# Projection stage: whole-batch order of output matmuls, residual, statistics and the radix-4 transform on PE, ACT, DVE and Pool

A Trainium2 kernel in raw Bass, reviewed for correctness before it was run.

## The reference

~~~python
import numpy as np
import jax
import jax.numpy as jnp
def _softmax(x, axis=-1):
    return jax.nn.softmax(x, axis=axis)
def _gelu(x):
    return jax.nn.gelu(x, approximate=True)
def _silu(x):
    return jax.nn.silu(x)
def _sigmoid(x):
    return jax.nn.sigmoid(x)
def _layernorm(x, axis=-1, eps=1e-05):
    m = jnp.mean(x, axis=axis, keepdims=True)
    v = jnp.var(x, axis=axis, keepdims=True)
    return (x - m) / jnp.sqrt(v + eps)
def _scatter_add(tgt, idx, src, axis=0):
    return tgt.at[idx].add(src)
def _segment_sum(src, seg, n):
    return jax.ops.segment_sum(src, seg, n)
kernel_name = 'mk_adaln_d1_jaxref_r4_7dadcc'
def setup_inputs(seed: int=0):
    np.random.seed(seed)
    _w = jnp.asarray
    def _L0_attn_setup():
        import jax, jax.numpy as jnp
        import numpy as np
        import math
        B, T, H = (2, 512, 512)
        NH = 16
        HS = H // NH
        ROPE_BASE = 10000.0
        def apply_rope(x):
            hs = x.shape[-1]
            t = jnp.arange(x.shape[2], dtype=jnp.float32)
            inv_freq = 1.0 / ROPE_BASE ** (jnp.arange(0, hs, 2, dtype=jnp.float32) / hs)
            ang = t[:, None] * inv_freq[None, :]
            cos, sin = (jnp.cos(ang), jnp.sin(ang))
            x1, x2 = (x[..., 0::2], x[..., 1::2])
            out_even = x1 * cos - x2 * sin
            out_odd = x1 * sin + x2 * cos
            return jnp.stack([out_even, out_odd], axis=-1).reshape(x.shape)
        key = jax.random.key(seed)
        ks = jax.random.split(key, 9)
        s = 1.0 / math.sqrt(H)
        inp = {'x': jax.random.normal(ks[0], (B, T, H), dtype=jnp.float32)}
        for i, name in enumerate(['q', 'k', 'v', 'o']):
            inp[f'W{name}'] = jax.random.normal(ks[1 + i], (H, H), dtype=jnp.float32) * s
            inp[f'b{name}'] = jax.random.normal(ks[5 + i], (H,), dtype=jnp.float32) * 0.01
        return inp
    _L0_attn_in = _L0_attn_setup()
    def _L0_ffn_setup():
        import jax, jax.numpy as jnp
        import numpy as np
        HIDDEN = 512
        INTER = 2048
        SCALE = 64.0
        def fwht(x):
            orig_shape = x.shape
            n = orig_shape[-1]
            x = x.reshape(-1, n)
            h = 1
            while h < n:
                x = x.reshape(-1, n // (2 * h), 2, h)
                a, b = (x[:, :, 0, :], x[:, :, 1, :])
                x = jnp.stack([a + b, a - b], axis=2).reshape(-1, n)
                h *= 2
            return (x / jnp.sqrt(jnp.asarray(n, x.dtype))).reshape(orig_shape)
        key = jax.random.key(seed)
        ks = jax.random.split(key, 8)
        inp = jax.random.normal(ks[0], (4, 512, HIDDEN), dtype=jnp.float32)
        SU_ug = jnp.where(jax.random.bernoulli(ks[1], 0.5, (HIDDEN,)), 1.0, -1.0).astype(jnp.float32)
        SU_dp = jnp.where(jax.random.bernoulli(ks[2], 0.5, (INTER,)), 1.0, -1.0).astype(jnp.float32)
        Wscale_ug = jax.random.uniform(ks[3], (2 * INTER,), jnp.float32, 0.5, 1.5)
        Wscale_dp = jax.random.uniform(ks[4], (HIDDEN,), jnp.float32, 0.5, 1.5)
        W_up = jax.random.normal(ks[5], (INTER, HIDDEN), dtype=jnp.float32) * 0.02
        W_gate = jax.random.normal(ks[6], (INTER, HIDDEN), dtype=jnp.float32) * 0.02
        W_down = jax.random.normal(ks[7], (HIDDEN, INTER), dtype=jnp.float32) * 0.02
        return {'input': inp, 'SU_ug': SU_ug, 'SU_dp': SU_dp, 'Wscale_ug': Wscale_ug, 'Wscale_dp': Wscale_dp, 'W_up': W_up, 'W_gate': W_gate, 'W_down': W_down}
    _L0_ffn_in = _L0_ffn_setup()
    _L0_c = _w((lambda *s: np.random.randn(*s).astype(np.float32) * 0.05)(4, 512))
    _L0_wmod = _w((lambda *s: np.random.randn(*s).astype(np.float32) * 0.05)(512, 6 * 512) * 512 ** (-0.5))
    _d = {'L0_attn_x': _L0_attn_in['x'], 'L0_attn_Wq': _L0_attn_in['Wq'], 'L0_attn_bq': _L0_attn_in['bq'], 'L0_attn_Wk': _L0_attn_in['Wk'], 'L0_attn_bk': _L0_attn_in['bk'], 'L0_attn_Wv': _L0_attn_in['Wv'], 'L0_attn_bv': _L0_attn_in['bv'], 'L0_attn_Wo': _L0_attn_in['Wo'], 'L0_attn_bo': _L0_attn_in['bo'], 'L0_ffn_SU_ug': _L0_ffn_in['SU_ug'], 'L0_ffn_SU_dp': _L0_ffn_in['SU_dp'], 'L0_ffn_Wscale_ug': _L0_ffn_in['Wscale_ug'], 'L0_ffn_Wscale_dp': _L0_ffn_in['Wscale_dp'], 'L0_ffn_W_up': _L0_ffn_in['W_up'], 'L0_ffn_W_gate': _L0_ffn_in['W_gate'], 'L0_ffn_W_down': _L0_ffn_in['W_down'], 'L0_c': _L0_c, 'L0_wmod': _L0_wmod}
    _x0 = _d['L0_attn_x']
    _d['L0_attn_x'] = jax.random.normal(jax.random.fold_in(jax.random.key(seed), 1), (4, 512, 512), dtype=_x0.dtype)
    del _x0
    return _d
def reference(L0_attn_x, L0_attn_Wq, L0_attn_bq, L0_attn_Wk, L0_attn_bk, L0_attn_Wv, L0_attn_bv, L0_attn_Wo, L0_attn_bo, L0_ffn_SU_ug, L0_ffn_SU_dp, L0_ffn_Wscale_ug, L0_ffn_Wscale_dp, L0_ffn_W_up, L0_ffn_W_gate, L0_ffn_W_down, L0_c, L0_wmod):
    def _L0_attn_ref(x, Wq, bq, Wk, bk, Wv, bv, Wo, bo):
        import jax, jax.numpy as jnp
        import numpy as np
        import math
        B, T, H = (2, 512, 512)
        NH = 16
        HS = H // NH
        ROPE_BASE = 10000.0
        def apply_rope(x):
            hs = x.shape[-1]
            t = jnp.arange(x.shape[2], dtype=jnp.float32)
            inv_freq = 1.0 / ROPE_BASE ** (jnp.arange(0, hs, 2, dtype=jnp.float32) / hs)
            ang = t[:, None] * inv_freq[None, :]
            cos, sin = (jnp.cos(ang), jnp.sin(ang))
            x1, x2 = (x[..., 0::2], x[..., 1::2])
            out_even = x1 * cos - x2 * sin
            out_odd = x1 * sin + x2 * cos
            return jnp.stack([out_even, out_odd], axis=-1).reshape(x.shape)
        Bsz, Tl, h = x.shape
        q = (x @ Wq + bq).reshape(Bsz, Tl, NH, HS).transpose(0, 2, 1, 3)
        k = (x @ Wk + bk).reshape(Bsz, Tl, NH, HS).transpose(0, 2, 1, 3)
        v = (x @ Wv + bv).reshape(Bsz, Tl, NH, HS).transpose(0, 2, 1, 3)
        q = apply_rope(q)
        k = apply_rope(k)
        scale = 1.0 / math.sqrt(HS)
        attn = jnp.einsum('bhqd,bhkd->bhqk', q, k) * scale
        attn = jax.nn.softmax(attn, axis=-1)
        tril = jnp.tril(jnp.ones((Tl, Tl), dtype=attn.dtype))
        attn = attn * tril[None, None, :, :]
        out = jnp.einsum('bhqk,bhkd->bhqd', attn, v)
        o = out.transpose(0, 2, 1, 3).reshape(Bsz, Tl, h)
        return o @ Wo + bo
    def _L0_ffn_ref(input, SU_ug, SU_dp, Wscale_ug, Wscale_dp, W_up, W_gate, W_down):
        import jax, jax.numpy as jnp
        import numpy as np
        HIDDEN = 512
        INTER = 2048
        SCALE = 64.0
        def fwht(x):
            orig_shape = x.shape
            n = orig_shape[-1]
            x = x.reshape(-1, n)
            h = 1
            while h < n:
                x = x.reshape(-1, n // (2 * h), 2, h)
                a, b = (x[:, :, 0, :], x[:, :, 1, :])
                x = jnp.stack([a + b, a - b], axis=2).reshape(-1, n)
                h *= 2
            return (x / jnp.sqrt(jnp.asarray(n, x.dtype))).reshape(orig_shape)
        n = SU_ug.shape[0]
        x = input.reshape(-1, n)
        x = fwht(x * SU_ug) / SCALE
        x_up = x @ W_up.T * (Wscale_ug[:INTER] * SCALE)
        x_gate = x @ W_gate.T * (Wscale_ug[INTER:] * SCALE)
        x = jax.nn.silu(x_gate) * x_up
        x = fwht(x * SU_dp) / SCALE
        x = x @ W_down.T * (Wscale_dp * SCALE)
        return x.reshape(input.shape)
    x = L0_attn_x
    mod = (_silu(L0_c) @ L0_wmod).reshape(L0_c.shape[0], 6, 1, -1)
    sa, ca, ga, sb, cb, gb = (mod[:, 0], mod[:, 1], mod[:, 2], mod[:, 3], mod[:, 4], mod[:, 5])
    ga = (2 * (ga >= 0) - 1) * jnp.maximum(jnp.abs(ga), 0.25)
    gb = (2 * (gb >= 0) - 1) * jnp.maximum(jnp.abs(gb), 0.25)
    h = _layernorm(x, axis=-1) * (1 + ca) + sa
    x = x + ga * _L0_attn_ref(h, L0_attn_Wq, L0_attn_bq, L0_attn_Wk, L0_attn_bk, L0_attn_Wv, L0_attn_bv, L0_attn_Wo, L0_attn_bo)
    h = _layernorm(x, axis=-1) * (1 + cb) + sb
    x = x + gb * _L0_ffn_ref(h, L0_ffn_SU_ug, L0_ffn_SU_dp, L0_ffn_Wscale_ug, L0_ffn_Wscale_dp, L0_ffn_W_up, L0_ffn_W_gate, L0_ffn_W_down)
    return x
_drawn_inputs = setup_inputs
def setup_inputs(seed=0):
    import zlib
    import numpy as np
    out = dict(_drawn_inputs(seed))
    spreads = {}
    factors = {'L0_attn_Wq': 5.162,
     'L0_attn_bq': 8.0,
     'L0_attn_Wk': 5.137,
     'L0_attn_bk': 8.0,
     'L0_attn_Wv': 4.218,
     'L0_attn_bv': 8.0,
     'L0_attn_Wo': 4.186,
     'L0_attn_bo': 39.745,
     'L0_ffn_Wscale_ug': 5.067,
     'L0_ffn_Wscale_dp': 7.46}
    for name, (base, spread) in spreads.items():
        noise = np.random.default_rng([zlib.crc32(name.encode()), seed]).standard_normal(out[name].shape)
        drawn = base * np.exp(spread * noise) if base else spread * noise
        out[name] = jnp.asarray(drawn.astype(out[name].dtype))
    for name, factor in factors.items():
        out[name] = (out[name] * factor).astype(out[name].dtype)
    return out
~~~

## The kernel before

This version passed the check below.

Parts that the change does not touch are left out, as marked.

~~~python
from contextlib import ExitStack
import numpy as np
import concourse.bass as bass
from concourse import mybir
F32 = mybir.dt.float32
F32R = mybir.dt.float32r
ALU = mybir.AluOpType
ACT = mybir.ActivationFunctionType
AX = mybir.AxisListType
P = 128
B = 4
T = 512
H = 512
NT = T // P
KB = H // P
NH = 16
HS = H // NH
HG = P // HS
G = NH // HG
U = HG * NT
INTER = 2048
IB = INTER // P
NE = 8
EB = IB // NE
WEIGHT_STEPS = 4 * EB
EPS = 1e-5
SCORE_SCALE = float(np.float32(HS) ** -0.5)
ROPE_BASE = 10000.0
R_BQ, R_BK, R_BV, R_WUG, R_SUU, R_SUD, R_C, R_N = 0, 4, 8, 12, 44, 48, 64, 80
# ... lines 30 to 33 left out
def rope_tables():
# ... lines 35 to 39 left out
    return [np.ascontiguousarray(np.tile(a, (HG, 1))).astype(np.float32) for a in (c, s)]
# ... lines 41 to 45 left out
def build_program(nc, a, stop=4):
    ctx = ExitStack()
    def sem(name):
        return ctx.enter_context(nc.semaphore(name))
    def dram(name, shape):
        return nc.dram_tensor(name, shape, F32, kind="Internal").ap()
    with ctx:
# ... lines 53 to 56 left out
        def keep(name, shape, dt=F32):
            return ctx.enter_context(nc.sbuf_tensor(name, shape, dt))
# ... lines 59 to 64 left out
        bank = [ctx.enter_context(nc.psum_tensor(f"bank{i}", [P, 512], F32)) for i in range(8)]
# ... lines 66 to 87 left out
def stage_attention(nc, a, sem, bank, t):
    ctx = ExitStack()
    with ctx:
        def sb(name, shape, dt=F32):
            return ctx.enter_context(nc.sbuf_tensor(name, shape, dt))
# ... lines 93 to 125 left out
        NPT, NPB = len(pt_bank), 4
        s_of = [u % 3 for u in range(U - 1)] + [1]
        s_back = [next(d for d in range(1, U) if s_of[(u - d) % U] == s_of[u]) for u in range(U)]
        S_FREE = max(s_back)
# ... lines 130 to 146 left out
        SENT = 3 * HG * 16
        V_AT, Q_AT, K_AT, PARTS = 0, 8, 12, 3
        V_TURN = U - 1
        TURN, EVAC = 1, 2
        SUMS = (11, 2)
        R_AT = 3
        OUT_AT = SUMS[1] + NT + 1
        LT_GROUP, LT_AT = G - 2, 4
        STATS_AT, NORM_AT = (4, 8, 9, 10), (14, 15, 16, 17)
        MOD_GROUP, MOD_COPY, MOD_AT = G - 1, 4, 8
        FLY_LEVELS, FLY_PIECES = 4, 4
        FLY_AT = range(0, 3 * FLY_LEVELS * FLY_PIECES, 3)
        ROTATE = OUT_AT + 1
# ... lines 160 to 186 left out
        TR_FINAL = tr_use(last_b, MOD_GROUP, "mod", True) + 1
# ... lines 188 to 391 left out
        def _(act):
# ... lines 393 to 395 left out
            act.sem_inc(s["tr_free"], 1)
            def split_hi(w):
                act.wait_ge(s[f"w_loaded{w}"], 16)
                nc.scalar.activation(w_hi[w][:], w_raw[w], ACT.Copy).then_inc(s["w_split_hi"], 1)
# ... lines 400 to 405 left out
            nc.scalar.activation(silu_c[:, :, 0:B], s_bank[0][:, R_C:R_N].rearrange("p (b k) -> p k b", b=B),
                                 ACT.Silu).then_inc(s["silu_done"], 1)
            split_hi(0)
            act.wait_ge(s["mod_psum"], 1)
            for n in range(2):
# ... lines 411 to 442 left out
            for kb in range(KB):
                evac_norm(0, kb, kb)
            split_hi(1)
            split_hi(2)
            act.wait_ge(s["bias_scaled"], 1)
            evac_qk(0, 0, 0)
# ... lines 449 to 700 left out
                if not last and g == LT_GROUP - 1 and u == STATS_AT[-1] + 2:
                    power(b + 1)
            def tail(u):
                if u < EVAC:
                    mask(B * G * U + u - EVAC, u - EVAC + U)
            on_loop(pool, step, tail)
def weight_step(nc, t, j, out):
    if j < 2 * EB:
        which, ib = divmod(j, EB)
        for kb in range(KB):
            ins = nc.tensor.transpose(out[:, kb * P:(kb + 1) * P], t["raw_ug"][:, which, ib, kb * P:(kb + 1) * P],
                                      t["ident"][:])
    elif j % 2 == 0:
        ib = j // 2 - EB
        for ht in range(KB):
            ins = nc.tensor.transpose(out[:, ht * P:(ht + 1) * P], t["raw_dn"][:, ht, ib * P:(ib + 1) * P], t["ident"][:])
    else:
        ins = nc.tensor.matmul(out[:], t["had"][:], t["wd_t"][:], start=True, stop=True)
    return ins
def weight_parts(slot, j):
    if j < 2 * EB:
        which, ib = divmod(j, EB)
        return [w[:, which, :, ib * P:(ib + 1) * P] for w in slot[0:2]]
    return [w[:, j // 2 - EB, :] for w in slot[2:4]]
def weight_source(j, out):
    return out[:].rearrange("p (k n) -> p k n", k=KB) if j < 2 * EB else out[:]
def is_turned_down(j):
    return j >= 2 * EB and j % 2 == 0
def slice_rows(a, t):
    return (a["L0_ffn_W_up"].rearrange("(e i p) h -> e p i h", i=EB, p=P),
            a["L0_ffn_W_gate"].rearrange("(e i p) h -> e p i h", i=EB, p=P),
            t["wd_d"].rearrange("k p (e n) -> e p k n", n=EB * P))
def stage_project(nc, a, sem, bank, t):
    ctx = ExitStack()
    with ctx:
        def sb(name, shape, dt=F32):
            return ctx.enter_context(nc.sbuf_tensor(name, shape, dt))
        wo_hi = sb("wo_hi", [P, KB, H], F32R)
        wo_lo = sb("wo_lo", [P, KB, H], F32R)
        ot = (t["tile_a"][:], t["raw_ug"][:].rearrange("p a i n -> p (a i) n"))
        ot_hi = sb("ot_hi", [P, KB, T], F32R)
        ot_lo = sb("ot_lo", [P, KB, T], F32R)
        gates = sb("gates", [P, 2, 2, H])
        xs = sb("xs", [P, 3, NT, H])
        gated = sb("gated", [P, 2, H])
        xn = sb("xn", [P, NT, H])
        stats = sb("stats2", [P, NT, 6])
        mean_var = sb("mean_var2", [P, NT, 2])
        var_eps = sb("var_eps2", [P, NT])
        rstd = sb("rstd2", [P, NT])
        shift = sb("shift2", [P, NT])
        z = sb("z", [P, KB, T])
        z2 = t["tile_b"]
        wo_raw = z2
        gate_sign, gate_abs, gate, gate_out = (z[:, i, :] for i in range(4))
        mod_bias = xn[:, 0, :]
        y_bank, tr_bank, h_bank = bank[0:NT], bank[4:6], bank[6:8]
        prep_bank = y_bank[0:2]
        names = ("wo_hi_done wo_split ot_loaded0 ot_loaded1 gates_loaded x_loaded0 x_loaded1 x_loaded2 ot_hi_done ot_split y_psum "
                 "y_free x1_done x_biased stats_done aggr_done vareps_done rstd_done shift_done normed tr_psum tr_free "
                 "x1_stored0 x1_stored1 x1_stored2 x1_stored3 fly1 fly2 h_psum hi_done h_free "
                 "modc_psum modc_chain gate_chain bias_loaded gates_ready gates_stored ug_loaded dn_loaded "
                 "prep_psum prep_hi prep_lo wdt_done")
        s = {n: sem("c_" + n) for n in names.split()}
        block = ctx.enter_context(nc.Block())
        GA, SB, CB, GB = (slice(n * HS, n * HS + B) for n in range(4))
        x_by_batch = a["L0_attn_x"].rearrange("b (t p) h -> b p t h", p=P)
        attn_by_batch = t["attn_d"].rearrange("b g p t -> b p g t")
        rows_by_batch = t["mod_rows_d"].rearrange("i b h -> b i h")
        @block.sync
        def _(sp):
            up_rows, gate_rows, down_cols = slice_rows(a, t)
            def load_x(b):
                if b >= 3:
                    sp.wait_ge(s["normed"], (b - 2) * NT)
                    for tt in range(NT):
                        sp.wait_ge(s[f"x1_stored{tt}"], (b - 2) * 16)
                sp.dma_start(xs[:, b % 3, :, :], x_by_batch[b]).then_inc(s[f"x_loaded{b % 3}"], 16)
            def load_gates(b):
                sp.wait_ge(s["gates_stored"], 48)
                if b:
                    sp.wait_ge(s["gates_loaded"], b * 16)
                if b >= 2:
                    sp.wait_ge(s["x1_done"], (b - 1) * NT)
                sp.dma_start(gates[:, b % 2, :, :], rows_by_batch[b, 0:2].partition_broadcast(P)).then_inc(
                    s["gates_loaded"], 16)
            def load_ot(b):
                if b >= 2:
                    sp.wait_ge(s["ot_split"], (b - 1) * NT)
                sp.dma_start(ot[b % 2], attn_by_batch[b]).then_inc(s[f"ot_loaded{b % 2}"], 16)
            sp.dma_start(mod_bias[GA, :], a["L0_attn_bo"].partition_broadcast(B)).then_inc(s["bias_loaded"], 16)
            sp.dma_start(mod_bias[GB, :], a["L0_ffn_Wscale_dp"].partition_broadcast(B)).then_inc(s["bias_loaded"], 16)
            load_ot(1)
            load_x(0)
            sp.wait_ge(s["gates_ready"], 1)
            for i, (tile, rs) in enumerate(((gate, GA), (gate_out, GA), (gate_out, GB))):
                sp.dma_start(t["mod_rows_d"][i], tile[rs, :]).then_inc(s["gates_stored"], 16)
            load_gates(0)
            load_x(1)
            load_gates(1)
            load_ot(2)
            load_x(2)
            for b in range(B):
                for tt in range(NT):
                    sp.wait_ge(s["x1_done"], b * NT + tt + 1)
                    sp.dma_start(t["x1_d"][b, tt], xs[:, b % 3, tt, :]).then_inc(s[f"x1_stored{tt}"], 16)
                if b + 2 < B:
                    load_gates(b + 2)
                if b + 3 < B:
                    load_ot(b + 3)
                    load_x(b + 3)
                if b == 1:
                    sp.dma_start(t["raw_dn"][:], down_cols[0]).then_inc(s["dn_loaded"], 16)
                if b == 2:
                    sp.wait_ge(s["ot_split"], B * NT)
                    sp.dma_start(t["raw_ug"][:, 0, :, :], up_rows[0]).then_inc(s["ug_loaded"], 16)
                    sp.dma_start(t["raw_ug"][:, 1, :, :], gate_rows[0]).then_inc(s["ug_loaded"], 16)
            for tt in range(NT):
                sp.wait_ge(s[f"x1_stored{tt}"], B * 16)
        @block.tensor
        def _(pe):
            def output(b, tts):
                for tt in tts:
                    ts = slice(tt * P, (tt + 1) * P)
                    pe.wait_ge(s["ot_split"], b * NT + tt + 1)
                    if b:
                        pe.wait_ge(s["y_free"], (b - 1) * NT + tt + 1)
                    for kb in range(KB):
                        if b == 0 and tt == 0:
                            pe.wait_ge(s["wo_split"], kb + 1)
                        for n, (ot_, wo_) in enumerate(((ot_hi, wo_hi), (ot_lo, wo_hi), (ot_hi, wo_lo))):
                            ins = nc.tensor.matmul(y_bank[tt][:], ot_[:, kb, ts], wo_[:, kb, :],
                                                   start=kb == 0 and n == 0, stop=kb == KB - 1 and n == 2)
                    ins.then_inc(s["y_psum"], 1)
            def transposes(b):
                for kb in range(KB):
                    if b or kb >= 2:
                        pe.wait_ge(s["tr_free"], b * KB + kb - 1)
                    for tt in range(NT):
                        if kb == 0:
                            pe.wait_ge(s["normed"], b * NT + tt + 1)
                        ins = nc.tensor.transpose(tr_bank[kb % 2][:, tt * P:(tt + 1) * P],
                                                  xn[:, tt, kb * P:(kb + 1) * P], t["ident"][:])
                    ins.then_inc(s["tr_psum"], 1)
            def hadamard_128(b):
                pe.wait_ge(s["fly2"], b * 2 + 2)
                for kb in range(KB):
                    if b or kb >= 2:
                        pe.wait_ge(s["h_free"], b * KB + kb - 1)
                    nc.tensor.matmul(h_bank[kb % 2][:], t["had"][:], z[:, kb, :], start=True,
                                     stop=True).then_inc(s["h_psum"], 1)
            def weights(steps):
                pe.wait_ge(s["y_free"], (B - 1) * NT + len(prep_bank))
                for j in steps:
                    if j == 0:
                        pe.wait_ge(s["ug_loaded"], 32)
                    if j == 2 * EB:
                        pe.wait_ge(s["dn_loaded"], 16)
                    if j >= 2:
                        pe.wait_ge(s["prep_lo"], sum(not is_turned_down(i) for i in range(j - 1)))
                    if j > 2 * EB:
                        pe.wait_ge(s["wdt_done"], sum(is_turned_down(i) for i in range(j)))
                    weight_step(nc, t, j, prep_bank[j % 2]).then_inc(s["prep_psum"], 1)
            for n, rs in enumerate((SB, CB)):
                for kb in range(KB):
                    ins = nc.tensor.transpose(tr_bank[n][:, kb * B:(kb + 1) * B],
                                              t["mod_acc"][rs, kb * P:(kb + 1) * P], t["ident"][rs, rs])
                ins.then_inc(s["modc_psum"], 1)
            pe.wait_ge(s["modc_chain"], 2)
            output(0, range(NT))
            for b in range(B - 1):
                output(b + 1, range(0, 2))
                if b:
                    hadamard_128(b - 1)
                transposes(b)
                output(b + 1, range(2, NT))
            hadamard_128(B - 2)
            weights(range(0, 2))
            transposes(B - 1)
            weights(range(2, 6))
            hadamard_128(B - 1)
            weights(range(6, WEIGHT_STEPS))
        @block.scalar
        def _(act):
            def split_hi(b, tt):
                ts = slice(tt * P, (tt + 1) * P)
                if b and tt == 0:
                    act.wait_ge(s[f"ot_loaded{b % 2}"], (b + 1) // 2 * 16)
                if b:
                    act.wait_ge(s["y_psum"], (b - 1) * NT + tt + 1)
                nc.scalar.activation(ot_hi[:, :, ts], ot[b % 2][:, :, ts], ACT.Copy).then_inc(s["ot_hi_done"], 1)
            def normalize(b):
                act.wait_ge(s["shift_done"], b + 1)
                if b:
                    act.wait_ge(s["tr_psum"], b * KB)
                for tt in range(NT):
                    nc.scalar.activation(xn[:, tt, :], xs[:, b % 3, tt, :], ACT.Identity, bias=shift[:, tt:tt + 1],
                                         scale=rstd[:, tt:tt + 1]).then_inc(s["normed"], 1)
            def evacuate(b):
                if b:
                    act.wait_ge(s["h_psum"], b * KB)
                for kb in range(KB):
                    act.wait_ge(s["tr_psum"], b * KB + kb + 1)
                    nc.scalar.activation(z[:, kb, :], tr_bank[kb % 2][:], ACT.Identity,
                                         bias=t["modc"][:, 2, kb, b:b + 1],
                                         scale=t["modc"][:, 3, kb, b:b + 1]).then_inc(s["tr_free"], 1)
            def transform_hi(b):
                for kb in range(KB):
                    act.wait_ge(s["h_psum"], b * KB + kb + 1)
                    nc.scalar.activation(t["h2_hi"][:, kb, b * T:(b + 1) * T], h_bank[kb % 2][:],
                                         ACT.Copy).then_inc(s["hi_done"], 1)
            def weights(steps):
                for j in steps:
                    act.wait_ge(s["prep_psum"], j + 1)
                    if is_turned_down(j):
                        nc.scalar.activation(t["wd_t"][:], prep_bank[j % 2][:], ACT.Copy).then_inc(s["wdt_done"], 1)
                    else:
                        nc.scalar.activation(weight_parts(t["slot0"], j)[0], weight_source(j, prep_bank[j % 2]),
                                             ACT.Copy).then_inc(s["prep_hi"], 1)
            for kb in range(KB):
                nc.scalar.activation(wo_hi[:, kb, :], wo_raw[:, kb, :], ACT.Copy).then_inc(s["wo_hi_done"], 1)
                if kb == 0:
                    split_hi(0, 0)
            for tt in range(1, NT):
                split_hi(0, tt)
            for tt in range(NT):
                split_hi(1, tt)
            act.wait_ge(s["modc_chain"], 2 + 2 * KB)
            for b in range(B - 1):
                normalize(b)
                if b + 2 < B:
                    for tt in range(0, 2):
                        split_hi(b + 2, tt)
                if b:
                    transform_hi(b - 1)
                evacuate(b)
                if b + 2 < B:
                    for tt in range(2, NT):
                        split_hi(b + 2, tt)
            transform_hi(B - 2)
            weights(range(0, 2))
            normalize(B - 1)
            evacuate(B - 1)
            weights(range(2, 6))
            transform_hi(B - 1)
            weights(range(6, WEIGHT_STEPS))
        @block.vector
        def _(dve):
            def split_lo(b, tt):
                ts = slice(tt * P, (tt + 1) * P)
                dve.wait_ge(s["ot_hi_done"], b * NT + tt + 1)
                nc.vector.tensor_tensor(ot_lo[:, :, ts], ot[b % 2][:, :, ts], ot_hi[:, :, ts].bitcast(F32),
                                        ALU.subtract).then_inc(s["ot_split"], 1)
            def residual(b, tts):
                for tt in tts:
                    i = b * NT + tt
                    x1 = xs[:, b % 3, tt, :]
                    if tt == 0:
                        dve.wait_ge(s["gates_loaded"], (b + 1) * 16)
                    dve.wait_ge(s["y_psum"], i + 1)
                    nc.vector.tensor_tensor(gated[:, tt % 2, :], y_bank[tt][:], gates[:, b % 2, 0, :],
                                            ALU.mult).then_inc(s["y_free"], 1)
                    if b + 1 < B:
                        split_lo(b + 1, tt)
                    dve.wait_ge(s["y_free"], i + 1)
                    dve.wait_ge(s["x_biased"], i + 1)
                    nc.vector.tensor_tensor(x1, gated[:, tt % 2, :], x1, ALU.add).then_inc(s["x1_done"], 1)
                    dve.wait_ge(s["x1_done"], i + 1)
                    nc.vector.bn_stats(stats[:, tt, :], x1).then_inc(s["stats_done"], 1)
            def statistics(b):
                dve.wait_ge(s["stats_done"], (b + 1) * NT)
                for tt in range(NT):
                    nc.vector.bn_aggr(mean_var[:, tt, :], stats[:, tt, :]).then_inc(s["aggr_done"], 1)
                dve.wait_ge(s["aggr_done"], (b + 1) * NT)
                nc.vector.tensor_scalar(var_eps[:], mean_var[:, :, 1], EPS, None, ALU.add).then_inc(s["vareps_done"], 1)
                dve.wait_ge(s["rstd_done"], b + 1)
                nc.vector.scalar_tensor_tensor(out=shift[:], in0=mean_var[:, :, 0], scalar=-1.0, in1=rstd[:],
                                               op0=ALU.mult, op1=ALU.mult).then_inc(s["shift_done"], 1)
            def transform_4(b):
                dve.wait_ge(s["tr_free"], (b + 1) * KB)
                v = z[:].rearrange("p (m a) n -> p m a n", a=2)
                w = z2[:].rearrange("p (m a) n -> p m a n", a=2)
                nc.vector.tensor_tensor(w[:, :, 1, :], v[:, :, 0, :], v[:, :, 1, :], ALU.subtract).then_inc(s["fly1"], 1)
                dve.wait_ge(s["fly1"], b * 2 + 2)
                nc.vector.tensor_tensor(z[:, 2:4, :], z2[:, 0:2, :], z2[:, 2:4, :], ALU.subtract).then_inc(s["fly2"], 1)
            def weights(steps):
                for j in steps:
                    if not is_turned_down(j):
                        dve.wait_ge(s["prep_hi"], sum(not is_turned_down(i) for i in range(j + 1)))
                        hi, lo = weight_parts(t["slot0"], j)
                        nc.vector.tensor_tensor(lo, weight_source(j, prep_bank[j % 2]), hi.bitcast(F32),
                                                ALU.subtract).then_inc(s["prep_lo"], 1)
            def transform_lo(b):
                for kb in range(KB):
                    dve.wait_ge(s["hi_done"], b * KB + kb + 1)
                    cs = slice(b * T, (b + 1) * T)
                    nc.vector.tensor_tensor(t["h2_lo"][:, kb, cs], h_bank[kb % 2][:], t["h2_hi"][:, kb, cs].bitcast(F32),
                                            ALU.subtract).then_inc(s["h_free"], 1)
            for kb in range(KB):
                dve.wait_ge(s["wo_hi_done"], kb + 1)
                nc.vector.tensor_tensor(wo_lo[:, kb, :], wo_raw[:, kb, :], wo_hi[:, kb, :].bitcast(F32),
                                        ALU.subtract).then_inc(s["wo_split"], 1)
                if kb == 0:
                    split_lo(0, 0)
            for tt in range(1, NT):
                split_lo(0, tt)
            acc = t["mod_acc"]
            nc.vector.tensor_scalar(gate_sign, acc[:], 0.0, 2.0, ALU.is_ge, ALU.mult).then_inc(s["gate_chain"], 1)
            nc.vector.scalar_tensor_tensor(out=gate_abs, in0=acc[:], scalar=-1.0, in1=acc[:],
                                           op0=ALU.mult, op1=ALU.max).then_inc(s["gate_chain"], 1)
            dve.wait_ge(s["gate_chain"], 2)
            nc.vector.tensor_scalar(gate_abs, gate_abs, 0.25, None, ALU.max).then_inc(s["gate_chain"], 1)
            dve.wait_ge(s["gate_chain"], 3)
            nc.vector.scalar_tensor_tensor(out=gate, in0=gate_sign, scalar=-1.0, in1=gate_abs,
                                           op0=ALU.add, op1=ALU.mult).then_inc(s["gate_chain"], 1)
            dve.wait_ge(s["gate_chain"], 4)
            dve.wait_ge(s["bias_loaded"], 32)
            nc.vector.tensor_tensor(gate_out[GA, :], gate[GA, :], mod_bias[GA, :], ALU.mult).then_inc(s["gate_chain"], 1)
            dve.wait_ge(s["gate_chain"], 5)
            nc.vector.scalar_tensor_tensor(out=gate_out[GB, :], in0=gate[GB, :], scalar=float(INTER) ** -0.5,
                                           in1=mod_bias[GB, :], op0=ALU.mult, op1=ALU.mult).then_inc(s["gates_ready"], 1)
            dve.wait_ge(s["modc_psum"], 2)
            modc = t["modc"]
            to_shift, to_scale = (tr_bank[n][:, 0:KB * B].rearrange("p (k b) -> p k b", k=KB) for n in range(2))
            nc.vector.tensor_copy(modc[:, 2, :, :], to_shift).then_inc(s["modc_chain"], 1)
            nc.vector.tensor_scalar(modc[:, 3, :, :], to_scale, 1.0, None, ALU.add).then_inc(s["modc_chain"], 1)
            dve.wait_ge(s["modc_chain"], 2)
            for n in (2, 3):
                for kb in range(KB):
                    nc.vector.tensor_scalar(modc[:, n, kb, :], modc[:, n, kb, :], t["cols"][:, R_SUU + kb:R_SUU + kb + 1],
                                            None, ALU.mult).then_inc(s["modc_chain"], 1)
            residual(0, range(NT))
            statistics(0)
            for b in range(B - 1):
                residual(b + 1, range(0, 2))
                if b:
                    transform_lo(b - 1)
                transform_4(b)
                residual(b + 1, range(2, NT))
                statistics(b + 1)
            transform_lo(B - 2)
            weights(range(0, 2))
            transform_4(B - 1)
            weights(range(2, 6))
            transform_lo(B - 1)
            weights(range(6, WEIGHT_STEPS))
        @block.gpsimd
        def _(pool):
            def add_bias(b):
                pool.wait_ge(s[f"x_loaded{b % 3}"], (b // 3 + 1) * 16)
                pool.wait_ge(s["gates_loaded"], (b + 1) * 16)
                for tt in range(NT):
                    x = xs[:, b % 3, tt, :]
                    nc.gpsimd.tensor_tensor(x, x, gates[:, b % 2, 1, :], ALU.add).then_inc(s["x_biased"], 1)
            def transform_4(b):
                pool.wait_ge(s["tr_free"], (b + 1) * KB)
                v = z[:].rearrange("p (m a) n -> p m a n", a=2)
                w = z2[:].rearrange("p (m a) n -> p m a n", a=2)
                nc.gpsimd.tensor_tensor(w[:, :, 0, :], v[:, :, 0, :], v[:, :, 1, :], ALU.add).then_inc(s["fly1"], 1)
                pool.wait_ge(s["fly1"], b * 2 + 2)
                nc.gpsimd.tensor_tensor(z[:, 0:2, :], z2[:, 0:2, :], z2[:, 2:4, :], ALU.add).then_inc(s["fly2"], 1)
            add_bias(0)
            add_bias(1)
            for b in range(B):
                pool.wait_ge(s["vareps_done"], b + 1)
                nc.gpsimd.tensor_tensor(rstd[:], var_eps[:], t["neg_half"][:], ALU.pow).then_inc(s["rstd_done"], 1)
                if b + 2 < B:
                    add_bias(b + 2)
                transform_4(b)
def stage_ffn(nc, a, sem, bank, t):
    ctx = ExitStack()
    with ctx:
        def sb(name, shape, dt=F32):
            return ctx.enter_context(nc.sbuf_tensor(name, shape, dt))
        slots = [t["slot0"], slice_tiles(sb, 1)]
        act_f = sb("act_f", [P, 2, T])
        act_hi = sb("act_hi", [P, 2, EB, T], F32R)
        act_lo = sb("act_lo", [P, 2, EB, T], F32R)
        acc = sb("acc", [P, B * NT, H])
        out_gate = sb("out_gate", [P, 2, H])
        x1 = (t["tile_a"], t["tile_b"])
        g_bank, u_bank, y_bank, prep_bank = bank[0:2], bank[2:4], bank[4:6], bank[6:8]
        names = ("ug_loaded dn_loaded prep_psum prep_hi prep_lo wdt_done g_psum u_psum silu_done "
                 "act_done act_hi_done act_split y_psum acc_done acc_zero og_loaded0 og_loaded1 x1_loaded0 x1_loaded1 "
                 "out_gated out_done out_stored act_passed")
        s = {n: sem("d_" + n) for n in names.split()}
        block = ctx.enter_context(nc.Block())
        STEPS = 2 * B * EB
        PAIRS = NE // 2
        SPLITS = sum(not is_turned_down(j) for j in range(WEIGHT_STEPS))
        TURNS = WEIGHT_STEPS - SPLITS
        fs = t["ffn_scale"]
        x1_by_batch = t["x1_d"].rearrange("b t p h -> b p t h")
        out_by_batch = a["out"].rearrange("b (t p) h -> b p t h", p=P)
        def on_loop(engine, step, tail):
            step(0, 0, True, False)
            with engine.Fori(0, PAIRS - 1) as pair:
                for w in range(1, STEPS):
                    step(pair, w, False, False)
                step(pair + 1, 0, False, False)
            for w in range(1, STEPS):
                step(PAIRS - 1, w, False, True)
            tail()
        @block.sync
        def _(sp):
            up_rows, gate_rows, down_cols = slice_rows(a, t)
            def load(e):
                sp.dma_start(t["raw_ug"][:, 0, :, :], up_rows[e]).then_inc(s["ug_loaded"], 16)
                sp.dma_start(t["raw_ug"][:, 1, :, :], gate_rows[e]).then_inc(s["ug_loaded"], 16)
            load(1)
            sp.dma_start(t["raw_dn"][:], down_cols[1]).then_inc(s["dn_loaded"], 16)
            for b in range(2):
                sp.dma_start(x1[b][:], x1_by_batch[b]).then_inc(s[f"x1_loaded{b}"], 16)
                sp.dma_start(out_gate[:, b, :], t["mod_rows_d"][2, b].partition_broadcast(P)).then_inc(s[f"og_loaded{b}"], 16)
            with sp.Fori(2, NE) as e:
                sp.wait_ge(s["prep_psum"], e * WEIGHT_STEPS - 2 * WEIGHT_STEPS + 2 * EB)
                load(e)
                sp.wait_ge(s["prep_psum"], e * WEIGHT_STEPS - WEIGHT_STEPS - 1)
                sp.dma_start(t["raw_dn"][:], down_cols[e]).then_inc(s["dn_loaded"], 16)
            for b in range(1, B):
                sp.wait_ge(s["out_done"], b * NT)
                sp.dma_start(out_by_batch[b - 1], acc[:, (b - 1) * NT:b * NT, :]).then_inc(s["out_stored"], 16)
                if b + 1 < B:
                    sp.dma_start(x1[(b + 1) % 2][:], x1_by_batch[b + 1]).then_inc(s[f"x1_loaded{(b + 1) % 2}"], 16)
                    sp.dma_start(out_gate[:, (b + 1) % 2, :], t["mod_rows_d"][2, b + 1].partition_broadcast(P)).then_inc(
                        s[f"og_loaded{(b + 1) % 2}"], 16)
            for tt in range(NT):
                at = (B - 1) * NT + tt
                sp.wait_ge(s["out_done"], at + 1)
                sp.dma_start(out_by_batch[B - 1][:, tt, :], acc[:, at, :]).then_inc(s["out_stored"], 16)
            sp.wait_ge(s["out_stored"], 16 * (B - 1 + NT))
        @block.tensor
        def _(pe):
            pe.sem_inc(s["y_psum"], 2 * NT)
            def up_gate(i, slot, b, ib):
                hi, lo = slot[0:2]
                pe.wait_ge(s["act_done"], i + 1)
                for which, bk, done in ((1, g_bank, "g_psum"), (0, u_bank, "u_psum")):
                    for kb in range(KB):
                        for n, (w, h) in enumerate(((hi, t["h2_hi"]), (hi, t["h2_lo"]), (lo, t["h2_hi"]))):
                            ins = nc.tensor.matmul(bk[ib % 2][:], w[:, which, kb, ib * P:(ib + 1) * P],
                                                   h[:, kb, b * T:(b + 1) * T], start=kb == 0 and n == 0,
                                                   stop=kb == KB - 1 and n == 2)
                    ins.then_inc(s[done], 1)
            def down(n_, slot, half):
                hi, lo = slot[2:4]
                pe.wait_ge(s["act_split"], n_ * EB + EB + 2)
                for tt in range(NT):
                    ts = slice(tt * P, (tt + 1) * P)
                    pe.wait_ge(s["acc_done"], n_ * NT + tt + 1)
                    for ib in range(EB):
                        for n, (x, w) in enumerate(((act_hi, hi), (act_lo, hi), (act_hi, lo))):
                            ins = nc.tensor.matmul(y_bank[tt % 2][:], x[:, half, ib, ts], w[:, ib, :],
                                                   start=ib == 0 and n == 0, stop=ib == EB - 1 and n == 2)
                    ins.then_inc(s["y_psum"], 1)
            def step(pair, w, first, last):
                odd, j = divmod(w, B * EB)
                b, ib = divmod(j, EB)
                e = pair * 2 + odd
                if j == 0 and not first:
                    pe.wait_ge(s["prep_lo"], (e - 1) * SPLITS + 2 * EB + 1)
                up_gate(pair * STEPS + w, slots[odd], b, ib)
                if not (last and odd):
                    if j == 0:
                        pe.wait_ge(s["ug_loaded"], 32 * e + 32)
                    if j == 2 * EB:
                        pe.wait_ge(s["dn_loaded"], 16 * e + 16)
                    if j:
                        pe.wait_ge(s["prep_lo"], e * SPLITS + 1 + sum(not is_turned_down(i) for i in range(j - 1)))
                    if j > 2 * EB:
                        pe.wait_ge(s["wdt_done"], e * TURNS + sum(is_turned_down(i) for i in range(j)))
                    weight_step(nc, t, j, prep_bank[j % 2]).then_inc(s["prep_psum"], 1)
                if ib == 0 and not first:
                    n_ = pair * 2 * B + w // EB
                    before = (w // EB - 1) % (2 * B)
                    if b == 1:
                        pe.wait_ge(s["prep_lo"], e * SPLITS + 1)
                    down(n_ - 1, slots[before // B], before % 2)
            def tail():
                down(NE * B - 1, slots[1], (B - 1) % 2)
            on_loop(pe, step, tail)
        @block.scalar
        def _(act):
            def step(pair, w, first, last):
                odd, j = divmod(w, B * EB)
                ib = j % EB
                i = pair * STEPS + w
                e = pair * 2 + odd
                wait_apart(act, s["act_passed"], (s["g_psum"], i + 1), (s["act_split"], i + 1))
                nc.scalar.activation(act_f[:, ib % 2, :], g_bank[ib % 2][:], ACT.Silu,
# ... lines 1191 to 1254 left out
_CONSTANTS = {
# ... lines 1256 to 1260 left out
def kernel(**inputs):
# ... lines 1262 to 1265 left out
    for name, value in [*inputs.items(), *_CONSTANTS.items()]:
        value = np.ascontiguousarray(value)
        arrays[f"in_{name}"] = value
        aps[name] = nc.dram_tensor(f"in_{name}", value.shape, mybir.dt.from_np(value.dtype), kind="ExternalInput").ap()
    aps["out"] = nc.dram_tensor("out_0", (B, T, H), F32, kind="ExternalOutput").ap()
# ... lines 1271 to 1273 left out
~~~

## The change

The projection stage no longer splits each batch's output projection and residual into two halves around the transposes and the butterfly. Each engine now handles a whole batch at once: PE runs all four output tiles of batch b+1 before transposing batch b, and DVE finishes the residual and layernorm statistics of b+1 before `transform_4(b)`. ACT does all four high splits right after `normalize`. Pool computes `rstd` for the next batch before its share of the previous batch's butterfly, so normalization of the next batch can start earlier and the code is simpler.

~~~diff
--- before.py
+++ after.py
@@ -818,10 +818,10 @@
             for tt in range(NT):
                 sp.wait_ge(s[f"x1_stored{tt}"], B * 16)
         @block.tensor
         def _(pe):
-            def output(b, tts):
-                for tt in tts:
+            def output(b):
+                for tt in range(NT):
                     ts = slice(tt * P, (tt + 1) * P)
                     pe.wait_ge(s["ot_split"], b * NT + tt + 1)
                     if b:
                         pe.wait_ge(s["y_free"], (b - 1) * NT + tt + 1)
@@ -866,15 +866,14 @@
                     ins = nc.tensor.transpose(tr_bank[n][:, kb * B:(kb + 1) * B],
                                               t["mod_acc"][rs, kb * P:(kb + 1) * P], t["ident"][rs, rs])
                 ins.then_inc(s["modc_psum"], 1)
             pe.wait_ge(s["modc_chain"], 2)
-            output(0, range(NT))
+            output(0)
             for b in range(B - 1):
-                output(b + 1, range(0, 2))
+                output(b + 1)
                 if b:
                     hadamard_128(b - 1)
                 transposes(b)
-                output(b + 1, range(2, NT))
             hadamard_128(B - 2)
             weights(range(0, 2))
             transposes(B - 1)
             weights(range(2, 6))
@@ -928,16 +927,13 @@
             act.wait_ge(s["modc_chain"], 2 + 2 * KB)
             for b in range(B - 1):
                 normalize(b)
                 if b + 2 < B:
-                    for tt in range(0, 2):
+                    for tt in range(NT):
                         split_hi(b + 2, tt)
                 if b:
                     transform_hi(b - 1)
                 evacuate(b)
-                if b + 2 < B:
-                    for tt in range(2, NT):
-                        split_hi(b + 2, tt)
             transform_hi(B - 2)
             weights(range(0, 2))
             normalize(B - 1)
             evacuate(B - 1)
@@ -950,10 +946,10 @@
                 ts = slice(tt * P, (tt + 1) * P)
                 dve.wait_ge(s["ot_hi_done"], b * NT + tt + 1)
                 nc.vector.tensor_tensor(ot_lo[:, :, ts], ot[b % 2][:, :, ts], ot_hi[:, :, ts].bitcast(F32),
                                         ALU.subtract).then_inc(s["ot_split"], 1)
-            def residual(b, tts):
-                for tt in tts:
+            def residual(b):
+                for tt in range(NT):
                     i = b * NT + tt
                     x1 = xs[:, b % 3, tt, :]
                     if tt == 0:
                         dve.wait_ge(s["gates_loaded"], (b + 1) * 16)
@@ -966,9 +962,8 @@
                     dve.wait_ge(s["x_biased"], i + 1)
                     nc.vector.tensor_tensor(x1, gated[:, tt % 2, :], x1, ALU.add).then_inc(s["x1_done"], 1)
                     dve.wait_ge(s["x1_done"], i + 1)
                     nc.vector.bn_stats(stats[:, tt, :], x1).then_inc(s["stats_done"], 1)
-            def statistics(b):
                 dve.wait_ge(s["stats_done"], (b + 1) * NT)
                 for tt in range(NT):
                     nc.vector.bn_aggr(mean_var[:, tt, :], stats[:, tt, :]).then_inc(s["aggr_done"], 1)
                 dve.wait_ge(s["aggr_done"], (b + 1) * NT)
@@ -1028,17 +1023,14 @@
             for n in (2, 3):
                 for kb in range(KB):
                     nc.vector.tensor_scalar(modc[:, n, kb, :], modc[:, n, kb, :], t["cols"][:, R_SUU + kb:R_SUU + kb + 1],
                                             None, ALU.mult).then_inc(s["modc_chain"], 1)
-            residual(0, range(NT))
-            statistics(0)
+            residual(0)
             for b in range(B - 1):
-                residual(b + 1, range(0, 2))
+                residual(b + 1)
                 if b:
                     transform_lo(b - 1)
                 transform_4(b)
-                residual(b + 1, range(2, NT))
-                statistics(b + 1)
             transform_lo(B - 2)
             weights(range(0, 2))
             transform_4(B - 1)
             weights(range(2, 6))
@@ -1063,11 +1055,13 @@
             add_bias(1)
             for b in range(B):
                 pool.wait_ge(s["vareps_done"], b + 1)
                 nc.gpsimd.tensor_tensor(rstd[:], var_eps[:], t["neg_half"][:], ALU.pow).then_inc(s["rstd_done"], 1)
+                if b:
+                    transform_4(b - 1)
                 if b + 2 < B:
                     add_bias(b + 2)
-                transform_4(b)
+            transform_4(B - 1)
 def stage_ffn(nc, a, sem, bank, t):
     ctx = ExitStack()
     with ctx:
         def sb(name, shape, dt=F32):
~~~

## The check

The check is the build for the chip, then a run in the instruction-level simulator with its race detector on. The run must end, and the outputs must be finite and agree with the reference within bounds. The ways it can end:

A. it passes
B. a data race: two accesses to the same memory (SBUF, PSUM or DRAM) that nothing orders, a PSUM bank conflict among them
C. a semaphore race: a wait that different increments can meet, or an increment or clear that is not ordered with a wait and can change what the wait sees
D. deadlock or hang: instructions wait on each other for ever, whether the build finds the cycle, the simulator stops, or the run times out
E. NaN or inf turns up in an output or on the way
F. wrong values: finite, but they differ from the reference by more than the check allows
G. a read of memory that was never written or still holds another tile's data, or an access out of bounds
H. the build refuses the kernel: no space, an operand or instruction that the hardware rules do not allow, or a check of the builder such as low-precision accumulation
I. the chip stops the program with an error

## The review, before the run

Constants: B = 4, NT = 4, KB = 4. Buffers most at risk are the single-copy ones whose reuse depended on the old order.

**`shift` and `rstd` (one buffer each, all batches).** DVE writes `shift` and Pool writes `rstd`. ACT reads both in `normalize(b)` as `bias=shift[:, tt:tt + 1], scale=rstd[:, tt:tt + 1]`. Neither writer waits on `normed`. Before the change, `statistics(b+1)` and Pool's next `pow` both followed `transform_4(b)`. That waits `tr_free >= (b + 1) * KB`, hence evacuation, transposes and `normed` of batch b. Now both run before `transform_4(b)`, so another path must order them.

- Batch 1 over batch 0: `residual(1)` holds `split_lo(2, tt)`, which waits `ot_hi_done` 9..12. ACT issues `split_hi(2, tt)` after `normalize(0)` in its in-order stream, so the overwrite is ordered through DVE and `vareps_done` 2.
- Batch 2 over batch 1: `split_lo(3, tt)` waits `ot_hi_done` 13..16, after `normalize(1)`. Ordered the same way.
- Batch 3 over batch 2: `if b + 1 < B: split_lo(b + 1, tt)` is false in `residual(3)`, and ACT has no `split_hi(4)`. This path is gone.

Other routes for batch 3:

- DVE waits `y_psum` 13..16. PE's `output(3)` now precedes `transposes(2)`. It needs `ot_split` 16 and `y_free` 12. The last `normed` PE has seen is 8, from `transposes(1)`.
- DVE waits `x_biased` 13..16. Pool's `add_bias(3)` needs `gates_loaded` 64 and the second load of `x_loaded0`. `load_x(3)` waits only `normed` 4.
- DVE's earlier `transform_4(1)` waits `tr_free` 8, which is `evacuate(1)`, just before `normalize(2)` on ACT.
- `transform_lo(1)` waits `hi_done` 8, which does lie after `normalize(2)`. It comes after the statistics of batch 3.
- Pool runs `pow(2)`, `transform_4(1)` (`tr_free` 8), then waits `vareps_done` 4 and runs `pow(3)`. It has seen nothing later from ACT.

So Pool's `pow(3)` into `rstd` and DVE's batch-3 write of `shift` are unordered against ACT's reads in `normalize(2)`. In simulated time ACT probably finishes first, because DVE has a butterfly and four residual tiles to do. Values may come out right, but a detector that follows semaphores should report the pair. This place deserves the least trust.

**Deadlock.** `output(1)` needs `split_lo(1)` from `residual(0)`, whose `split_hi(1)` precedes the ACT loop. `split_hi(2)` needs `y_psum` 5..8, and `output(1)` precedes `transposes(0)`. Pool's `transform_4(b-1)` meets DVE's after both finish the statistics of b. `hadamard_128(0)` needs `h_free` from `transform_lo(0)`, after `residual(2)`, which needs `output(2)` and `split_hi(3)`. No cycle.

**`var_eps`.** DVE waits `rstd_done` b+1 before the next batch's write. Safe.

**`z`, `z2`.** `evacuate(b)` waits `h_psum` b*KB, behind both `fly2` increments. Safe.

**`xn`, `tr_bank`.** `normalize` waits `tr_psum` b*KB; transposes wait `tr_free`. Safe.

**`ot_hi`, `ot_lo`, raw `ot`.** Guarded by `y_psum`, `ot_hi_done` and `ot_split`; counts are unchanged. Safe.

**`y_bank` and `prep_bank`.** `y_free` and its target 14 still hold. Safe.

**`xs`, `gates`.** `load_x(3)` waits `normed` 4 and the stores; `load_gates` waits `x1_done`. Safe.

**Semaphore totals.** Every producer still increments as often as before. `fly1` and `fly2` waits need both engines' increments, and the next batch's cannot arrive early.

**Shapes, dtypes, numerics, space.** No operand changed.

Chances: A 8%, B 85%, C 1%, D 2%, E 0.5%, F 2%, G 0.5%, H 0.5%, I 0.5%.

Forecast: B.

## The result

The version failed with a data race.

~~~text
RaceCondition: Single-core race (core 0)
WRITE(rstd2) without proper synchronization with prior op READ(rstd2) which is Activation instruction #660, but this WRITE is only synchronized with Activation instructions through #659.
Prior Instruction I-5581 : ACT Activation wait:S[c_tr_psum]>=8 out=[dt.float32@xn_set:[[2048, 128], [1, 512]]] in=[dt.float32@xs_set+4096:[[6144, 128], [1, 512]], dt.float32@shift2_set:[[4, 128], [1, 1]], dt.float32@rstd2_set:[[4, 128], [1, 1]], 0] func=ActivationFunctionType.Identity  update:S[c_normed]++1
Current Instruction I-5967 :  PL TensorTensor wait:S[c_vareps_done]>=4 out=[dt.float32@rstd2_set:[[4, 128], [1, 4]]] in=[dt.float32@var_eps2_set:[[4, 128], [1, 4]], dt.float32@neg_half_set:[[4, 128], [1, 4]]] op=AluOpType.pow  update:S[c_rstd_done]++1
~~~

## The repair

A later version passed the same check. Against the failing version:

~~~diff
--- before.py
+++ after.py
@@ -1049,18 +1049,20 @@
                 v = z[:].rearrange("p (m a) n -> p m a n", a=2)
                 w = z2[:].rearrange("p (m a) n -> p m a n", a=2)
                 nc.gpsimd.tensor_tensor(w[:, :, 0, :], v[:, :, 0, :], v[:, :, 1, :], ALU.add).then_inc(s["fly1"], 1)
                 pool.wait_ge(s["fly1"], b * 2 + 2)
                 nc.gpsimd.tensor_tensor(z[:, 0:2, :], z2[:, 0:2, :], z2[:, 2:4, :], ALU.add).then_inc(s["fly2"], 1)
             add_bias(0)
             add_bias(1)
             for b in range(B):
                 pool.wait_ge(s["vareps_done"], b + 1)
+                if b:
+                    pool.wait_ge(s["normed"], b * NT)
                 nc.gpsimd.tensor_tensor(rstd[:], var_eps[:], t["neg_half"][:], ALU.pow).then_inc(s["rstd_done"], 1)
                 if b:
                     transform_4(b - 1)
                 if b + 2 < B:
                     add_bias(b + 2)
             transform_4(B - 1)
 def stage_ffn(nc, a, sem, bank, t):
     ctx = ExitStack()
     with ctx:
~~~

## Why

**The fault.** `rstd` and `shift` are single buffers used again for every batch. ACT reads both in `normalize(b)`. Pool overwrites `rstd` with the `ALU.pow` instruction, and the wait placed directly before it is for `vareps_done`. Nothing there waits for `normed`, so the overwrite is ordered only if some other path happens to pass through ACT.

**The two instructions.**
- The read waits `S[c_tr_psum]>=8`. `normalize` waits `b * KB`, so b = 2. Its input `xs_set+4096` is batch slot 2 of `xs` (2 * 4 * 512), tile 0. It is the first activation of `normalize(2)`.
- The write waits `S[c_vareps_done]>=4`, which is `b + 1`, so it is `pow(3)`.

**Before the change.** DVE ran `transform_4(2)` before `statistics(3)`. `transform_4(2)` waits `tr_free` 12, which means `evacuate(2)` is done, and ACT issues that after `normalize(2)`. So `vareps_done` 4 carried the ordering. Pool's own `transform_4(2)`, which preceded `pow(3)`, carried it too.

**After the change.** The statistics of batch 3 sit at the end of `residual(3)`, ahead of `transform_4(2)` on DVE. Pool runs `pow(3)` ahead of its `transform_4(2)`. Before `pow(3)` the furthest ACT progress that either engine has waited for is `tr_free` 8, in `transform_4(1)`. That is the last instruction of `evacuate(1)`, which stands directly before `normalize(2)` on ACT. The message's "only synchronized with Activation instructions through #659", with the read at #660, agrees with this.

Batches 1 and 2 escape through a side path. `residual(1)` and `residual(2)` contain `split_lo(b + 1, tt)`, which waits for `ot_hi_done` up to 12 and 16. ACT issues those splits after `normalize(0)` and `normalize(1)`. For batch 3 the test `if b + 1 < B` is false, and that path is gone.

**The Pool move was needed.** With the new DVE order and the old Pool order, Pool's `transform_4(0)` would stand before `pow(1)` and wait `fly1` 2. On DVE, `residual(1)` would stand before `transform_4(0)` and wait `rstd_done` 2. Each would wait for the other (not run).

**The repair.** Its two added lines are `if b:` and `pool.wait_ge(s["normed"], b * NT)`. For b = 3 the wait is for 12, which only the fourth activation of `normalize(2)` reaches. So `pow(3)` follows every read of batch 2's `rstd`.

The same wait covers `shift`. DVE writes batch 3's `shift` after `rstd_done` 4, and `pow(3)` now raises that only after `normed` 12.

This cures the fault: a true write-after-read order now exists. For b = 1 and 2 the wait repeats an order that already held. It closes no cycle, because `normalize(b - 1)` needs nothing that follows `pow(b)`. The repair touches nothing else, and the new order of the stage stays.

**What is not settled.** The tool stopped at `rstd`. That `shift` was also unordered follows from the code, not from a report. Whether the values would have come out right was not shown.

## On a chip

The hazard is real on a chip: the Trainium skill's "Trainium Architecture — The Big Picture" says engines run independently and are ordered only by semaphores. If Pool's `pow(3)` overtook ACT inside `normalize(2)`, some rows of batch 2 would be scaled with batch 3's `rstd`, with nothing in the code to report it. By the code ACT has a long lead, since Pool must first see DVE's `transform_4(1)` and the four tiles of `residual(3)`, so harm looks unlikely; no chip run is shown.

## The review in hindsight

The review named the buffer, the two engines and the batch that the tool reported. The deciding step was to follow the order batch by batch rather than stop at the first two. It found `split_lo(b + 1, tt)` covering batches 1 and 2, then saw that "`if b + 1 < B: split_lo(b + 1, tt)` is false in `residual(3)`". It then closed the other routes for batch 3 with numbers: `normed` seen by PE is 8, `load_x(3)` waits `normed` 4, and `transform_4(1)` waits `tr_free` 8, "just before `normalize(2)` on ACT". That last point matches the message's #659 against #660.

It also separated likely timing from ordering and so chose B over F. The tool does list the read as the prior instruction. Its claim that `shift` is unordered too is sound by the code, though the message reports only `rstd`.

## What to carry to other kernels

When work is moved earlier on one engine, list the single-copy buffers that it overwrites and find, for each, the wait that puts the overwrite after the last read. If that order was carried by an unrelated wait that used to come first, the move can remove it. Check the last trips separately, because a guard such as `if b + 1 < B` can take away the instruction that carried the order. A direct wait on the reader's own semaphore, such as `normed`, does not depend on such paths.
